# A change to a kernel

A Trainium2 kernel in raw Bass. Each change is traced through the code before it is run; then its result is given, and at the end why.

## The inputs

The reference program's inputs, by name, type and shape:

~~~text
x: float32 [8, 256, 256]
ctx_1024: float32 [8, 120, 256]
mask_1x1xSxS2_ik0: int32 [1, 1, 256, 120]
L0_xattn_w_q: float32 [256, 256]
L0_xattn_w_k: float32 [256, 256]
L0_xattn_w_v: float32 [256, 256]
L0_xattn_w_o: float32 [256, 256]
L0_ffn_gate_w: float32 [256, 64]
L0_ffn_shared_gate_w: float32 [256, 1]
L0_ffn_shared_gate_up_w: float32 [256, 1024]
L0_ffn_shared_down_w: float32 [512, 256]
L0_ffn_expert_gate_up_w: float32 [64, 256, 256]
L0_ffn_expert_down_w: float32 [64, 128, 256]
L1_xattn_W_q: float32 [256, 256]
L1_xattn_b_q: float32 [256]
L1_xattn_W_k: float32 [256, 256]
L1_xattn_b_k: float32 [256]
L1_xattn_W_v: float32 [256, 256]
L1_xattn_b_v: float32 [256]
L1_xattn_W_o: float32 [256, 256]
L1_xattn_b_o: float32 [256]
L1_ffn_gate_weight: float32 [32, 256]
L1_ffn_gate_bias: float32 [32]
L1_ffn_w_gate: float32 [32, 256, 128]
L1_ffn_w_up: float32 [32, 256, 128]
L1_ffn_w_down: float32 [32, 128, 256]
L1_ffn_shared_w_gate: float32 [256, 128]
L1_ffn_shared_w_up: float32 [256, 128]
L1_ffn_shared_w_down: float32 [128, 256]
L1_ffn_anchor_w_gate: float32 [16, 256, 64]
L1_ffn_anchor_w_up: float32 [16, 256, 64]
L1_ffn_anchor_w_down: float32 [16, 64, 256]
~~~

## The kernel

This version passes the check below. Parts that the changes do not touch are left out, as marked.

~~~python
import numpy as np
import concourse.bass as bass
from concourse import mybir
from contextlib import ExitStack
F32 = mybir.dt.float32
I32 = mybir.dt.int32
U32 = mybir.dt.uint32
ALU = mybir.AluOpType
ACT = mybir.ActivationFunctionType
AX = mybir.AxisListType
P = 128
D = 256
NT = 16
NB = 8
SK = 120
H = 16
ROW = 280
E0 = 64
CAP = 128
R1 = 32
NA = 16
E1 = R1 + NA
T1 = 128
# ... lines 24 to 26 left out
NEW = 22
EARLY = 3
BIG = 65536.0
SEG = 17
DUM = R1 * SEG
SEG_A = DUM + 1
DUM_A = SEG_A + NA * SEG
BIG1 = 131072.0
OFF = 30000.0
# ... lines 36 to 41 stand in the diff
def constants():
    p = np.arange(P, dtype=np.float32)[:, None]
    j = np.arange(P, dtype=np.float32)[None, :]
    t = np.arange(NT, dtype=np.float32)[None, :, None] * P + p[:, :, None]
    k = np.arange(8, dtype=np.float32)[None, None, :]
    parts = [
        ("ident", (p == j)),
        ("upper", (p < j)),
        ("ones", np.ones((P, P))),
        ("d0", (t * K0 + k - OFF).reshape(P, -1)),
# ... lines 52 to 54 left out
        ("step", np.broadcast_to(np.where(j == 0, -1, P * j)[:, :16], (P, 16))),
        ("nb1", np.broadcast_to(BIG1 - P * (SEG * j + (j >= R1))[:, :E1], (P, E1))),
        ("part", p),
        ("pad", np.full((P, 8), NEG)),
        ("side", np.concatenate([p % 32 < 16, p % 32 >= 16], 1)),
        ("pair", np.broadcast_to((j[:, :64] < 16) | (j[:, :64] >= 48), (P, 64))),
    ]
    at, place, cols = 0, {}, []
    for name, a in parts:
        place[name] = (at, a.shape[1])
# ... lines 65 to 70 stand in the diff
    def wait_ge(self, name, n):
        if n > self.had.get(name, 0):
            self.engine.wait_ge(self.sems[name], n)
            self.had[name] = n
# ... lines 75 to 77 left out
    def up(self):
        self.n += 1
        return self.sem, 1
WNAMES = ["wq0", "wk0", "wv0", "wo0", "wq1", "wk1", "wv1", "wo1"]
SIGNALS = (
    ["l_c", "l_ct", "l_mask", "l_wr0", "l_s0", "l_small", "out"]
    + [f"l_x{i}" for i in range(4)] + ["l_" + n for n in WNAMES]
    + [f"sc{i}" for i in range(6)] + ["z_b0", "z_y0", "z_dum"]
    + [f"ew{i}" for i in range(NEW // 2)] + [f"bx{i}" for i in range(4)] + [f"yt{i}" for i in range(3)]
    + [f"yl{i}" for i in range(3)] + [f"w1_{i}" for i in range(8)] + [f"wa_{i}" for i in range(4)]
    + ["pad_s", "pad_a"] + [f"yf{i}" for i in range(4)] + [f"ya{i}" for i in range(4)]
    + ["p_z", "p_va", "p_set", "p_y", "p_xc"]
    + ["s_kt", "s_tr", "s_q", "s_v", "s_s", "s_t", "s_o", "s_wo", "s_h2t", "s_rt", "s_ps"]
    + ["s_gu", "s_dn", "s_ta", "s_g", "s_t2", "s_y", "s_tot", "s_tab"]
    + ["a_own", "a_kt", "a_ln", "a_ht", "a_q", "a_ex", "a_pt", "a_rc", "a_ln2", "a_h2t", "a_d", "a_sig", "a_ew", "a_sco"]
    + ["a_ss", "a_sl", "a_at", "a_yt"]
    + ["dv", "d_ln", "d_h", "d_v", "d_cap", "d_mx", "d_pt", "d_cx", "d_x", "d_ln2", "d_hr", "d_lg", "d_sn", "d_sel", "d_ps"]
    + ["d_sum", "d_ri", "d_as", "d_add", "d_xt", "d_wc", "d_di", "d_ac", "d_va", "d_kt", "d_bq", "d_xc", "d_tot", "d_pad", "d_cnt"]
    + ["d_tab", "d_te", "d_xf", "d_out"]
)
def build(nc, a, out):
    place = constants()[1]
    ncst = sum(n for _, n in place.values())
    buf0 = nc.dram_tensor("buf0", [E0 * P, ROW], F32)
    buf1 = nc.dram_tensor("buf1", [(DUM_A + 1) * P, ROW], F32)
    yb0 = nc.dram_tensor("yb0", [2048 * K0, D], F32)
    yb1 = nc.dram_tensor("yb1", [2048 * 6, D], F32)
    yba = nc.dram_tensor("yba", [2048, D], F32)
    x_d = a["x"].rearrange("b s d -> (b s) d").rearrange("(n p) d -> p n d", p=P)
    out_d = out.rearrange("b s d -> (b s) d").rearrange("(n p) d -> p n d", p=P)
    with ExitStack() as ctx:
        def sb(name, shape, dt=F32):
            return ctx.enter_context(nc.sbuf_tensor(name, shape, dt))
        PS = ctx.enter_context(nc.psum_tensor("PS", [P, 8, 512], F32))
        C = sb("C", [P, ncst])
        def cst(name):
            o, n = place[name]
            return C[:, o:o + n]
# ... lines 116 to 128 left out
        TE = sb("TE", [P, NTL])
        TI = sb("TI", [P, NTL], I32)
# ... lines 131 to 145 left out
        SUM = sb("SUM", [P, 2, 64])
# ... lines 147 to 156 left out
        Z = sb("Z", [P, ROW])
        TU = sb("TU", [P, NTL], I32)
        PAD = sb("PAD", [P, E1], I32)
        TOT = sb("TOT", [P, E1])
# ... lines 161 to 165 left out
        R = sb("R", [P, NR])
# ... lines 167 to 191 left out
        SM = reg(3 * 960).rearrange("p (s h k) -> p s h k", s=3, h=8)
# ... lines 193 to 198 left out
        SEL = reg(256).rearrange("p (s e) -> p s e", s=4)
# ... lines 200 to 207 left out
        EWR = [R[:, o:o + 768] for o in ring_at]
# ... lines 209 to 211 left out
        W1 = R[:, 0:24576].rearrange("p (e n) -> p e n", e=R1)
        WA = R[:, 24576:28672].rearrange("p (l n) -> p l n", l=NA)
        WD = R[0:64, 28672:32768].rearrange("p (l n) -> p l n", l=NA)
        YF = R[:, 0:NT * 1536].rearrange("p (s n) -> p s n", s=NT)
        YA = R[:, 24576:24576 + NT * D].rearrange("p (s n) -> p s n", s=NT)
        CM3 = SG0R[:, 0:E1 * 16].rearrange("p (e j) -> p e j", j=16)
        PADF = SG0R[:, E1 * 16:E1 * 17]
        sg1 = WS1[:, 0:256].rearrange("p (c n) -> p c n", c=2)
        su1 = WS1[:, 256:512].rearrange("p (c n) -> p c n", c=2)
# ... lines 221 to 226 stand in the diff
        def chunks(name):
            return a[name].rearrange("(c p) n -> p c n", p=P)
# ... lines 229 to 233 left out
        def misc(*key):
            return PS[:, spot[key], 0:256]
# ... lines 236 to 241 left out
        def tr2(e, out_, src):
            e.transpose(out_[:, 0:128], src[:, 0:128], ident)
            return e.transpose(out_[:, 128:256], src[:, 128:256], ident)
        def pause(n):
            for _ in range(n):
                yield
        def step(active):
            for g in list(active):
# ... lines 250 to 256 stand in the diff
                w.wait_ge(f"sc{s}", (n // 6 + 1) * 128 if l == 0 else (3 if s < 4 else 2) * 128 + (n // 6 + 1) * 112)
        def waits_x(w, l, n):
            if l == 0:
                w.wait_ge(f"l_x{n // 4}", 16)
            elif n in (0, 2):
                w.wait_ge("d_xc", n // 2 + 1)
            else:
                w.wait_ge("p_xc", 1 if n == 1 else n - 1)
        def sweep(l, main, prepare, finish, first, behind, each=None):
# ... lines 266 to 283 left out
        def _(e):
            w = Once(e, S)
            def attention(l, behind, ready):
# ... lines 287 to 299 left out
                if l:
                    w.wait_ge("d_xt", E0)
                    w.wait_ge("d_ac", E0)
# ... lines 303 to 384 left out
                def finish(n, active):
# ... lines 386 to 393 left out
                    mm(e, bank("wo", n, sem="d_x", n=16 * l + n + 1), pairs).then_inc(S["s_wo"], 1)
                    yield from pause(16)
                    w.wait_ge("d_hr", 16 * l + n + 1)
                    tr2(e, bank("h2t", n, sem="a_h2t", n=16 * l + n + 1), HR[:, n % 6, 0:D]).then_inc(S["s_h2t"], 1)
# ... lines 398 to 404 left out
                        yield from pause(18)
                    else:
# ... lines 407 to 413 stand in the diff
                        w.wait_ge("d_sum", 17 + n)
                    elif n:
                        w.wait_ge("d_sum", n)
# ... lines 417 to 419 left out
                    mm(e, m[:, 0:wd], [(upper, SEL[:, s, 0:wd]), (ones, SUM[:, k, 0:wd])]).then_inc(S["s_ps"], 1)
                    done.add(n)
                def main(u, slot):
# ... lines 423 to 425 left out
                    elif slot == 2 and 0 <= v < NU:
                        turn(v, 0)
                    elif slot == 3:
# ... lines 429 to 431 left out
                            scores(u + 1)
                done = set()
# ... lines 434 to 440 stand in the diff
                    yield from pause(8)
                    w.wait_ge("d_cnt", 4)
                    bank("tab", sem="d_tab", n=1)
                    m = PS[:, spot[1, "tab"], :]
                    for o, col in ((0, 3), (NTL, 2)):
                        e.matmul(m[:, o:o + T1], CNT[:, col:col + 1].broadcast_to([P, P]), ident, start=True, stop=True)
                        x = e.matmul(m[:, o + T1:o + NTL], CNT[:, col + 4:col + 5].broadcast_to([P, P]), ident[:, 0:TA],
# ... lines 448 to 450 left out
            def shared(l, nchunk, gate, up, down, ready, groups):
                k = nchunk * groups[0]
                for g in groups:
# ... lines 454 to 468 left out
                    for i in range(nchunk):
                        ws = k % 2
                        if k > 1:
                            w.wait_ge("d_as", 16 * l + k - 1)
# ... lines 473 to 476 left out
                    for j in range(4):
                        n, bk = 4 * g + j, (4, 6)[j % 2]
                        w.wait_ge("d_as", 16 * l + k)
                        if n > 1:
                            w.wait_ge("d_add", 16 * l + n - 1)
                        mm(e, PS[:, bk, 0:256],
                           [(AS_[:, (z0 + i) % 4, j * P:j * P + P], down(i)) for i in range(nchunk)]).then_inc(S["s_dn"], 1)
# ... lines 484 to 488 left out
            def turn_rows(i):
                j = i if i < E0 else i - E0
                w.wait_ge(f"bx{j % 4}", 16 * ((0 if i < E0 else 16) + j // 4 + 1))
                if j > 1:
                    w.wait_ge("d_xt", i - 1)
                tr2(e, PS[:, j % 2, 0:256], BX[:, j % 4, 0:D]).then_inc(S["s_ta"], 1)
            w.wait_ge("d_as", 4 * EARLY)
            w.wait_ge("d_add", 4 * EARLY)
            w.wait_ge("d_lg", 16)
            w.wait_ge("d_ps", 16)
            for i in range(E0 + 3):
                if i < E0:
                    turn_rows(i)
                if 0 <= i - 1 < E0:
# ... lines 503 to 509 stand in the diff
                        x = mm(e, PS[:, 2 + j % 2, o * P:o * P + P],
                               [(EWR[s][:, k * 256 + o * P:k * 256 + o * P + P], XT[:, j % 3, k, :]) for k in range(2)])
                    x.then_inc(S["s_g"], 1)
                if 0 <= i - 3 < E0:
                    j = i - 3
                    w.wait_ge("d_ac", j + 1)
                    if j > 1:
                        w.wait_ge("a_yt", j - 1)
                    e.matmul(PS[:, 4 + j % 2, 0:256], AC[:, j % 3, :], EWR[j % NEW][:, 512:768], start=True, stop=True).then_inc(
                        S["s_y"], 1)
            w.wait_ge("d_xt", E0)
            w.wait_ge("d_ac", E0)
# ... lines 522 to 530 left out
            w.wait_ge("d_add", 32)
            w.wait_ge("d_as", 20)
            w.wait_ge("a_sco", 16)
            w.wait_ge("d_cx", 32)
# ... lines 535 to 553 stand in the diff
                                     start=(k == 0), stop=(k == 1))
                    x.then_inc(S["s_g"], 1)
                if 0 <= i - 2 < NTL:
                    j, wd = i - 2, width(i - 2)
                    w.wait_ge("d_ac", E0 + j + 1)
                    if j > 1:
                        w.wait_ge("a_at", j - 1)
                    e.transpose(PS[0:wd, 6 + j % 2, 0:P], AC[:, j % 2, 0:wd], ident).then_inc(S["s_t2"], 1)
                if 0 <= i - 3 < NTL:
                    j, wd = i - 3, width(i - 3)
# ... lines 564 to 570 stand in the diff
        def _(e):
            w = Once(e, S)
            def w_load(i):
                dst, src, sem = (AW1 if i > 3 else AW0)[:, i % 4, :, :], chunks(WNAMES[i]), S["l_" + WNAMES[i]]
                if i % 4 < 3:
                    e.dma_start(dst, src).then_inc(sem, 16)
                else:
                    e.dma_start(dst[:, 0, :], src[:, 0, :]).then_inc(sem, 16)
                    e.dma_start(dst[0:64, 1, :], src[64:P, 1, :]).then_inc(sem, 16)
                    e.dma_start(dst[64:P, 1, :], src[0:64, 1, :]).then_inc(sem, 16)
            def x_load(i):
                e.dma_start(X[:, 4 * i:4 * i + 4, :], x_d[:, 4 * i:4 * i + 4, :]).then_inc(S[f"l_x{i}"], 16)
            e.dma_start(C[:, :], a["cst"]).then_inc(S["l_c"], 16)
# ... lines 584 to 596 left out
            for dst, src in (
                    (BV, a["bv"].partition_broadcast(P)), (BO[:, :], a["bo"].unsqueeze(0)), (BQK[:, :], a["bqk"]),
                    (GB[:, :], a["gbias"].partition_broadcast(P)), (WR1[:, :, :], chunks("gate1")),
                    (sg1, chunks("sg1")), (su1, chunks("su1")), (sd1, a["sd1"])):
# ... lines 601 to 611 stand in the diff
                    w.wait_ge("s_s", 64)
                    w.wait_ge("s_o", 32)
# ... lines 614 to 622 stand in the diff
                if i >= 4:
                    w.wait_ge("s_ta", i - 3)
                    w.wait_ge("d_wc", i - 3)
                e.dma_start(BX[:, i % 4, :], buf0[i * P:i * P + P, :]).then_inc(S[f"bx{i % 4}"], 16)
            for i in range(NT - 6, NT):
# ... lines 628 to 640 left out
            def yl_loads():
                for s in range(3):
                    w.wait_ge(f"yt{s}", 16 * ((E0 - s + 2) // 3))
# ... lines 644 to 651 left out
                waits_x(w, 1, NT - 1)
                w.wait_ge("s_v", 16)
                for g in range(2):
                    w1_load(g)
            yl_loads()
            w.wait_ge("s_wo", 32)
            w.wait_ge("s_o", 64)
            w.wait_ge("s_s", 128)
            for g in range(2, 6):
                w1_load(g)
            def pad(x):
# ... lines 663 to 684 stand in the diff
                else:
                    w.wait_ge("s_ta", E0)
                    w.wait_ge("d_wc", E0)
                e.dma_start(BX[:, i % 4, :], buf1t[bass.ds(r, 1), :, :].rearrange("a p r -> (a p) r")).then_inc(
# ... lines 689 to 698 stand in the diff
                if i < 8:
# ... lines 700 to 711 stand in the diff
                w.wait_ge(f"yt{s}", 16 * ((E0 + NTL - s + 2) // 3))
            for g in range(4):
                e.dma_start(YA[:, 4 * g:4 * g + 4, :], yva[:, 4 * g:4 * g + 4, :]).then_inc(S[f"ya{g}"], 16)
        @block.gpsimd
        def _(e):
            w = Once(e, S)
            e.memset(Z[:, :], 0.0).then_inc(S["p_z"], 1)
            e.memset(VAR, 0.0).then_inc(S["p_va"], 1)
            e.memset(SUM[:, :, :], 0.0).then_inc(S["p_set"], 1)
            e.memset(R8[:, :, :, :], NEG).then_inc(S["p_set"], 1)
            e.memset(GS[:, :, :], NEG).then_inc(S["p_set"], 1)
            def scatter(l, n):
                w.wait_ge("d_ri", 16 * l + n + 1)
# ... lines 725 to 727 left out
                for k in range(K1 if l else K0):
                    keep_pace(l)
                    e.indirect_dma_start(
# ... lines 731 to 733 left out
                        bounds_check=((DUM_A + 1) if l else E0) * P - 1, oob_is_err=False).then_inc(S[f"sc{n % 6}"], 16)
# ... lines 735 to 738 left out
            def keep_pace(l):
                u, slot = at_now
                if 0 <= u < NU:
                    if l == 0:
                        w.wait_ge(("d_cap", "d_cap", "d_mx", "d_mx", "a_ex", "a_ex")[slot], 2 * u + (1, 2, 1, 2, 2, 2)[slot])
                    else:
# ... lines 745 to 751 stand in the diff
                yield
            sweep(0, main, nothing, finish_of(0), None, [])
            def put_back(i, yb, bound):
                w.wait_ge("a_yt", i + 1)
                w.wait_ge("d_di", i + 1)
                j = i if i < E0 else i - E0
                e.indirect_dma_start(
                    out=yb[:, :], out_offset=bass.IndirectOffsetOnAxis(ap=DI[:, j:j + 1].bitcast(U32), axis=0),
                    in_=YT[:, i % 3, :], in_offset=None, bounds_check=bound, oob_is_err=False).then_inc(S[f"yt{i % 3}"], 16)
# ... lines 761 to 763 left out
            def y_add():
                for n in range(NT):
                    if n not in (0, 2):
# ... lines 767 to 769 left out
                        for wd in (512, 256):
                            w.wait_ge("p_y", py.n)
                            e.tensor_tensor(yl[:, 0:wd], yl[:, 0:wd], yl[:, wd:2 * wd], ALU.add).then_inc(*py.up())
                        w.wait_ge("p_y", py.n)
                        w.wait_ge("d_add", 16 if n >= 4 * EARLY else 4 * EARLY)
                        e.tensor_tensor(X[:, n, :], X[:, n, :], yl[:, 0:256], ALU.add).then_inc(S["p_xc"], 1)
                    yield from pause(7)
# ... lines 777 to 783 stand in the diff
            w = Once(e, S)
# ... lines 785 to 787 left out
            for u in (DUM, DUM_A):
                e.dma_start(buf1[u * P:u * P + P, :], Z[:, :]).then_inc(S["z_dum"], 16)
            b0f = buf0.rearrange("a b -> (a b)").rearrange("(p r n) -> p r n", p=P, n=ROW)
            y0f = yb0.rearrange("a b -> (a b)").rearrange("(p r n) -> p r n", p=P, n=D)
            places = [(b0f, r) for r in range(0, 64, 8)] + [(y0f, r) for r in range(0, 128, 8)]
            cleared = [0]
            def clear_one():
                if cleared[0] < len(places):
                    flat, r0 = places[cleared[0]]
                    cleared[0] += 1
                    wd = flat.shape[2]
                    e.dma_start(flat[:, r0:r0 + 8, :], Z[:, 0:wd].unsqueeze(1).broadcast_to([P, 8, wd])).then_inc(
                        S["z_b0" if cleared[0] <= 8 else "z_y0"], 16)
            def attention(l, each, behind, ready):
                for half in range(2):
                    w.wait_ge("s_kt", 4 * l + half + 1)
                    src = PS[:, half, 0:480].rearrange("p (b k) -> p b k", b=4)
                    for side in range(2):
                        dst = KALL[:, 0, 4 * half:4 * half + 4, side, :]
                        if l == 0:
                            w.wait_ge("l_c", 16)
                            e.activation(dst, src, ACT.Copy, scale=cst("side")[:, side:side + 1]).then_inc(S["a_kt"], 1)
                        else:
                            w.wait_ge("d_bq", 2)
                            e.activation(dst, src, ACT.Identity, bias=BKM[:, side:side + 1],
                                         scale=cst("side")[:, side:side + 1]).then_inc(S["a_kt"], 1)
# ... lines 814 to 818 left out
                def prepare(b):
# ... lines 820 to 824 left out
                    for i in range(2):
# ... lines 826 to 828 left out
                        e.copy(HT[:, s, :, i * P:i * P + P], two(misc(l, "ht", 2 * b + i))).then_inc(S["a_ht"], 1)
# ... lines 830 to 842 left out
                def exps(u, half):
                    z = u % 3
                    src = SM[:, z, 4 * half:4 * half + 4, :] if l == 0 else ps_scores(u, half)
# ... lines 846 to 911 left out
            def shared(l, nchunk, ready, groups):
                k = nchunk * groups[0]
                for g in groups:
                    while any(4 * g + j not in ready for j in range(4)):
                        yield
                    for i in range(nchunk):
# ... lines 918 to 920 left out
                        if k > 1:
                            w.wait_ge("d_as", (0, 16)[l] + k - 1)
# ... lines 923 to 930 left out
            def yt_out(i):
                j = i if i < E0 else i - E0
                w.wait_ge("s_y", i + 1)
                w.wait_ge("d_wc", i + 1)
                if i > 2:
                    w.wait_ge(f"yt{i % 3}", 16 * (i // 3))
                e.activation(YT[:, i % 3, :], PS[:, 4 + j % 2, 0:256], ACT.Copy, scale=WC[:, j % 8:j % 8 + 1]).then_inc(
                    S["a_yt"], 1)
            for i in range(E0 + 3):
                if 0 <= i - 1 < E0:
                    j = i - 1
                    w.wait_ge("s_g", j + 1)
                    if j > 1:
                        w.wait_ge("d_ac", j - 1)
# ... lines 945 to 951 left out
            attention(1, None, [shared(1, 1, ready1, range(4))], ready1)
            def pad(x):
# ... lines 954 to 983 stand in the diff
                    if j > 1:
                        w.wait_ge("d_ac", E0 + j - 1)
                    e.activation(SL[:, j % 2, 0:wd], PS[:, 2 + j % 2, 0:wd], ACT.Silu).then_inc(S["a_sl"], 1)
                if 0 <= i - 2 < NTL:
                    j, wd = i - 2, width(i - 2)
                    w.wait_ge("s_t2", j + 1)
                    if j > 1:
                        w.wait_ge("s_y", E0 + j - 1)
                    e.copy(AT[0:wd, j % 2, :], PS[0:wd, 6 + j % 2, 0:P]).then_inc(S["a_at"], 1)
# ... lines 993 to 999 left out
        def _(e):
# ... lines 1001 to 1010 left out
            def attention(l, route, rows, first, behind, ready, xc):
                for half in range(2):
                    w.wait_ge("s_kt", 4 * l + half + 3)
                    src = PS[:, 2 + half, 0:480].rearrange("p (b k) -> p b k", b=4)
                    for side in range(2):
                        dst, keep = KALL[:, 1, 4 * half:4 * half + 4, side, :], cst("side")[:, side:side + 1]
                        if l == 0:
                            e.tensor_scalar(dst, src, keep, None, ALU.mult).then_inc(S["d_kt"], 1)
                        else:
                            e.tensor_scalar(dst, src, BQK[:, 3:4], keep, ALU.add, ALU.mult).then_inc(S["d_kt"], 1)
# ... lines 1021 to 1089 left out
                def divide(n):
# ... lines 1091 to 1093 left out
                    if n > 1:
                        w.wait_ge("s_wo", 16 * l + n - 1)
                    e.tensor_tensor(CXT[:, s, :, :], two(PS[:, 6, 0:256]), two(RCT[:, s, :]), ALU.mult).then_inc(S["d_cx"], 1)
                def finish(n, active):
                    gs = 2 + n % 2
                    yield from pause(5)
                    w.wait_ge("s_wo", 16 * l + n + 1)
                    e.tensor_tensor(X[:, n, :], misc(l, "wo", n), X[:, n, :], ALU.add).then_inc(S["d_x"], 1)
# ... lines 1102 to 1106 left out
                    e.tensor_scalar(HR[:, n % 6, 0:D], X[:, n, :], MV[:, gs, 0, 0:1], NW[:, gs, 1, 0:1],
                                    ALU.subtract, ALU.mult).then_inc(S["d_hr"], 1)
                    yield from pause(8)
# ... lines 1110 to 1116 stand in the diff
                    if slot == 0 and here:
                        cap(u, 0) if l == 0 else highest(u, 0)
                    elif slot == 1 and here and l == 0:
                        cap(u, 1)
                    elif slot == 2 and here:
                        highest(u, 0 if l == 0 else 1)
                    elif slot == 3 and here and l == 0:
                        highest(u, 1)
                    elif slot == 4:
# ... lines 1126 to 1130 left out
            def shared(l, nchunk, ready, add, groups):
                k = nchunk * groups[0]
                for g in groups:
                    while any(4 * g + j not in ready for j in range(4)):
                        yield
                    for i in range(nchunk):
# ... lines 1137 to 1142 left out
                        e.tensor_tensor(AS_[:, z, :], SS_[:, ws, :], PS[:, 2 * ws + 1, :], ALU.mult).then_inc(S["d_as"], 1)
# ... lines 1144 to 1171 left out
                e.tensor_tensor(SEL[:, s, :], RP[:, s, :], LG[:, s, :], ALU.not_equal).then_inc(S["d_sel"], 1)
# ... lines 1173 to 1196 left out
                e.tensor_tensor(SUM[:, 1 - k, :], SUM[:, k, :], SEL[:, s, :], ALU.add).then_inc(S["d_sum"], 1)
# ... lines 1198 to 1207 left out
                e.tensor_scalar(RI[:, n % 6, :], K8[:, s, :], -1.0, BIG, ALU.mult, ALU.add).then_inc(S["d_ri"], 1)
# ... lines 1209 to 1217 left out
            e.tensor_scalar(BQK[:, 0:2], BQK[:, 0:2], 0.25, None, ALU.mult).then_inc(S["d_bq"], 1)
# ... lines 1219 to 1221 left out
            def matches(i, scalar):
                j = i if i < E0 else i - E0
                ids, dd, ww = (BX[:, j % 4, o:o + 8] for o in (256, 264, 272))
                e.scalar_tensor_tensor(out=JK[:, j % 2, 0, :], in0=ids, scalar=scalar, in1=dd, op0=ALU.is_equal, op1=ALU.mult,
                                       accum_out=DF[:, j % 4:j % 4 + 1]).then_inc(*dv.up())
                t = dv.n
                if j > 7:
                    w.wait_ge("a_yt", i - 7)
                e.scalar_tensor_tensor(out=JK[:, j % 2, 1, :], in0=ids, scalar=scalar, in1=ww, op0=ALU.is_equal, op1=ALU.mult,
                                       accum_out=WC[:, j % 8:j % 8 + 1]).then_inc(S["d_wc"], 1)
                w.wait_ge("dv", t)
                e.tensor_scalar(DI[:, j:j + 1], DF[:, j % 4:j % 4 + 1], OFF, None, ALU.add).then_inc(S["d_di"], 1)
# ... lines 1234 to 1238 left out
                e.tensor_copy(XT[:, j % 3, :, :], two(PS[:, j % 2, 0:256])).then_inc(S["d_xt"], 1)
# ... lines 1240 to 1251 left out
                    e.tensor_tensor(AC[:, j % 3, :], SL[:, j % 2, :], PS[:, 2 + j % 2, P:2 * P], ALU.mult).then_inc(S["d_ac"], 1)
# ... lines 1253 to 1265 left out
                        e.tensor_tensor(X[:, n, :], X[:, n, :], yl[:, 0:256], ALU.add).then_inc(S["d_xc"], 1)
                    xc.add(n)
                    yield from pause(7)
            def route1(n):
# ... lines 1270 to 1274 left out
                e.tensor_copy(mk[:, R1:40], cst("pad")[:, 0:8]).then_inc(*dv.up())
# ... lines 1276 to 1343 left out
                e.tensor_tensor(SEL[:, s, 0:R1], RP[:, s, 16:16 + R1], mk[:, 0:R1], ALU.not_equal).then_inc(*dv.up())
# ... lines 1345 to 1349 left out
                e.tensor_tensor(eq, idf[:, 0:6].unsqueeze(2).broadcast_to([P, 6, R1]),
                                cst("iota")[:, 0:R1].unsqueeze(1).broadcast_to([P, 6, R1]), ALU.is_equal).then_inc(*dv.up())
                t = dv.n
                yield
                w.wait_ge("dv", tc2)
# ... lines 1355 to 1360 stand in the diff
                yield
                w.wait_ge("dv", t)
# ... lines 1363 to 1376 left out
                e.reciprocal(SC1[:, s, 2:3], SC1[:, s, 1:2]).then_inc(*dv.up())
                t = dv.n
# ... lines 1379 to 1392 stand in the diff
                t = dv.n
                yield
                w.wait_ge("dv", t)
                e.max(K8[:, s, :], KEY[:, s, 0:E1]).then_inc(*dv.up())
# ... lines 1397 to 1399 left out
                e.tensor_scalar(RI[:, n % 6, :], K8[:, s, :], -1.0, BIG1, ALU.mult, ALU.add).then_inc(S["d_ri"], 1)
                pos_done.add(n)
            def add1(n, bank):
                e.tensor_tensor(X[:, n, :], PS[:, bank, 0:256], X[:, n, :], ALU.add).then_inc(S["d_add"], 1)
# ... lines 1404 to 1418 stand in the diff
                w.wait_ge("dv", dv.n)
                e.tensor_reduce(TIL[:, :], CM3, AX.X, ALU.add).then_inc(*dv.up())
                yield
                w.wait_ge("dv", dv.n)
                two_ = ((slice(0, R1), R1 - 1, 0, DUM), (slice(R1, E1), NA - 1, SEG_A, DUM_A))
                for es, top, lowest, dummy in two_:
                    e.tensor_tensor_scan(CUM[:, es], ones[:, 0:es.stop - es.start], TIL[:, es], 0.0, ALU.mult, ALU.add).then_inc(
# ... lines 1426 to 1428 left out
                w.wait_ge("d_pad", 1)
                part = cst("part")
                for i, (es, top, lowest, dummy) in enumerate(two_):
                    c = CNT[:, 4 * i:4 * i + 4]
                    e.tensor_scalar(CMP[:, es], CUM[:, es], part, 0.0, ALU.is_le, ALU.add, accum_out=c[:, 0:1]).then_inc(*dv.up())
# ... lines 1434 to 1437 left out
                for i, (es, top, lowest, dummy) in enumerate(two_):
                    c = CNT[:, 4 * i:4 * i + 4]
                    e.tensor_scalar(c[:, 2:3], c[:, 0:1], float(SEG), c[:, 1:2], ALU.mult, ALU.subtract).then_inc(*dv.up())
# ... lines 1441 to 1443 left out
                    e.tensor_scalar(c[:, 2:3], c[:, 2:3], float(dummy), None, ALU.min).then_inc(S["d_cnt"], 1)
                    e.tensor_scalar(c[:, 3:4], c[:, 0:1], float(top), None, ALU.min).then_inc(S["d_cnt"], 1)
# ... lines 1446 to 1448 left out
                e.tensor_copy(TI[:, :], m[:, 0:NTL]).then_inc(*dv.up())
                e.tensor_copy(TE[:, 0:T1], m[:, 0:T1]).then_inc(*dv.up())
                e.tensor_scalar(TE[:, T1:NTL], m[:, T1:NTL], float(R1), None, ALU.add).then_inc(*dv.up())
                e.tensor_copy(TU[:, :], m[:, NTL:2 * NTL]).then_inc(S["d_tab"], 1)
            combine = y_add()
            for _ in shared(0, 4, ready0, add0, range(EARLY, 4)):
                next(combine, None)
            ready1 = set()
# ... lines 1457 to 1463 stand in the diff
                w.wait_ge("d_add", 32)
                e.tensor_tensor(X[:, n, :], X[:, n, :], yl[:, 512:768], ALU.add).then_inc(*dv.up())
                e.tensor_tensor(yl[:, 0:256], yl[:, 0:256], yl[:, 256:512], ALU.add).then_inc(*dv.up())
                w.wait_ge("dv", dv.n)
                e.tensor_tensor(X[:, n, :], X[:, n, :], yl[:, 0:256], ALU.add).then_inc(S["d_xf"], 1)
            w.wait_ge("d_tab", 1)
            for i in range(NTL + 3):
# ... lines 1471 to 1477 stand in the diff
                    if j > 1:
# ... lines 1479 to 1494 stand in the diff
    g = {k: np.asarray(v) for k, v in inputs.items()}
    c = np.ascontiguousarray
    arrays = {
        "x": g["x"],
        "cst": constants()[0],
        "ctxT": c(g["ctx_1024"].reshape(NB * SK, D).T),
        "mask": c(g["mask_1x1xSxS2_ik0"].reshape(256, SK)),
# ... lines 1502 to 1504 left out
        "wv1": g["L1_xattn_W_v"], "wo1": g["L1_xattn_W_o"],
        "bqk": np.concatenate([g["L1_xattn_b_q"].reshape(2, P).T, g["L1_xattn_b_k"].reshape(2, P).T], 1),
# ... lines 1507 to 1517 stand in the diff
    for name, v in arrays.items():
        v = np.ascontiguousarray(v)
        feed["in_" + name] = v
        args[name] = nc.dram_tensor("in_" + name, v.shape, mybir.dt.from_np(v.dtype), kind="ExternalInput").ap()
    out = nc.dram_tensor("out_0", (NB, 256, D), F32, kind="ExternalOutput").ap()
# ... lines 1523 to 1525 left out
~~~

## The check

Each version is built for the chip and then run in the instruction-level simulator with its race detector on. The run must end, and the outputs must be finite and agree with the reference within bounds. A version can fail by a data race, a semaphore race, a deadlock, NaN or inf, wrong values, a read of memory that it has not written, or a refusal by the build. The simulator fills memory that was never written with NaN and refuses most reads of bytes that still belong to an earlier tile. The race detector takes semaphore waits and drains, with what follows from them, as order. Queue order serves between TensorE's matmuls and transposes, except in the row-tile case below; on another engine it does not order a compute instruction's write after an earlier compute instruction's read, whatever the distance. It also counts as data races, when nothing orders them, two engines on one PSUM bank and 32-partition quadrant, reads included; two matmuls from different row tiles of one tiling mode into one bank and quadrant; and two Pool instructions in which different Q7 cores both read or both write the same 16 partitions, the cores being counted from each operand's start partition. A wait on an engine's compute instruction covers its earlier compute instructions. Most reads of SBUF or PSUM bytes last written under another tensor's name are refused, padding included.

## Change 1, to the kernel above

~~~diff
--- before.py
+++ after.py
@@ -36,6 +36,7 @@
 NEG = -3.0e38
 EPS = 1e-5
 NTL = T1 + TA
+AHEAD, EVERY = 48, 4
 NU = 2 * NT
 LEAD = 9
 NR = 33856
@@ -65,6 +66,16 @@
         at += a.shape[1]
         cols.append(np.asarray(a, np.float32))
     return np.ascontiguousarray(np.concatenate(cols, 1)), place
+def tile_order():
+    order, anchors = list(range(AHEAD)), list(range(T1, NTL))
+    for i in range(AHEAD, T1):
+        order.append(i)
+        if (i + 1 - AHEAD) % EVERY == 0:
+            order.append(anchors.pop(0))
+    return order + anchors
+ORDER = tile_order()
+ROUTED = ORDER.index(T1 - 1) + 1
+FIRST_A = ORDER.index(T1)
 class Once:
     def __init__(self, engine, sems):
         self.engine, self.sems, self.had = engine, sems, {}
@@ -221,6 +232,7 @@
         sd1 = WS1[:, 512:768]
         yv0 = yb0.rearrange("(t k) d -> t (k d)", k=K0)
         yv1 = yb1.rearrange("(t k) d -> t (k d)", k=6)
+        yv1p = yv1.rearrange("(n p) m -> p n m", p=P)
         yva = yba.rearrange("(n p) d -> p n d", p=P)
         buf1t = buf1.rearrange("(u p) r -> u p r", p=P)
         S = {name: ctx.enter_context(nc.semaphore(name)) for name in SIGNALS}
@@ -250,7 +262,7 @@
                 if next(g, "end") == "end":
                     active.remove(g)
         def width(i):
-            return P if i < T1 else 64
+            return P if ORDER[i] < T1 else 64
         def scattered(w, l, n):
             if l or n >= 0:
                 s = n % 6
@@ -407,7 +419,7 @@
                         w.wait_ge("l_small", 128)
                         m = bank("rt", n, sem="a_sco", n=n + 1)
                         mm(e, m[:, 0:R1], [(H2T[:, i, n * P:n * P + P], WR1[:, i, :]) for i in range(2)]).then_inc(S["s_rt"], 1)
-                        yield from pause(30)
+                        yield from pause(21)
                     wd = E1 if l else 64
                     w.wait_ge("d_sel", 16 * l + n + 1)
                     if l:
@@ -434,7 +446,6 @@
                 def tables():
                     while NT - 1 not in done:
                         yield
-                    yield from pause(4)
                     w.wait_ge("d_sum", 33)
                     m = bank("tot", sem="d_tot", n=1)
                     mm(e, m[:, 0:E1], [(ones, SUM[:, 0, 0:E1])]).then_inc(S["s_tot"], 1)
@@ -503,7 +514,7 @@
                     j = i - 1
                     s = j % NEW
                     w.wait_ge("d_xt", j + 1)
-                    w.wait_ge(f"ew{s // 2}", 64 * (j // NEW + 1))
+                    w.wait_ge(f"ew{s // 2}", 32 * (j // NEW + 1))
                     if j > 1:
                         w.wait_ge("d_ac", j - 1)
                     for o in range(2):
@@ -535,19 +546,19 @@
             regs = {}
             for i in range(NTL + 3):
                 if i < NTL:
-                    regs[i] = e.value_load(TI[0:1, i:i + 1], min_val=0, max_val=(R1 if i < T1 else NA) - 1)
+                    regs[i] = e.value_load(TI[0:1, ORDER[i]:ORDER[i] + 1], min_val=0, max_val=(R1 if ORDER[i] < T1 else NA) - 1)
                     turn_rows(E0 + i)
                 if 0 <= i - 1 < NTL:
                     j, wd = i - 1, width(i - 1)
                     w.wait_ge("d_xt", E0 + j + 1)
-                    if j < T1:
-                        w.wait_ge(f"w1_{min(j // 4, 7)}", 160 if j // 4 > 5 else 80)
+                    if ORDER[j] < T1:
+                        w.wait_ge(f"w1_{min(ORDER[j] // 4, 7)}", 16)
                     else:
                         for g in range(4):
-                            w.wait_ge(f"wa_{g}", 80)
+                            w.wait_ge(f"wa_{g}", 32)
                     if j > 1:
                         w.wait_ge("d_ac", E0 + j - 1)
-                    src = W1 if j < T1 else WA
+                    src = W1 if ORDER[j] < T1 else WA
                     for k in range(2):
                         x = e.matmul(PS[:, 2 + j % 2, 0:2 * wd], XT[:, j % 3, k, :],
                                      src[:, bass.ds(regs[j], 1), k * 2 * wd:(k + 1) * 2 * wd].rearrange("p a n -> p (a n)"),
@@ -564,7 +575,7 @@
                     w.wait_ge("a_at", j + 1)
                     if j > 1:
                         w.wait_ge("a_yt", E0 + j - 1)
-                    src = W1[:, bass.ds(regs[j], 1), 512:768] if j < T1 else WD[:, bass.ds(regs[j], 1), :]
+                    src = W1[:, bass.ds(regs[j], 1), 512:768] if ORDER[j] < T1 else WD[:, bass.ds(regs[j], 1), :]
                     e.matmul(PS[:, 4 + j % 2, 0:256], AT[0:wd, j % 2, :], src.rearrange("p a n -> p (a n)"),
                              start=True, stop=True).then_inc(S["s_y"], 1)
         @block.sync
@@ -601,11 +612,7 @@
                 e.dma_start(dst, src).then_inc(S["l_small"], 16)
             def w1_load(g):
                 es = slice(4 * g, 4 * g + 4)
-                for k in range(2):
-                    for o, nm in enumerate(("w1g", "w1u")):
-                        e.dma_start(W1[:, es, k * 256 + o * P:k * 256 + o * P + P],
-                                    a[nm][es, k * P:k * P + P, :].rearrange("e p n -> p e n")).then_inc(S[f"w1_{g}"], 16)
-                e.dma_start(W1[:, es, 512:768], a["w1d"][es].rearrange("e p n -> p e n")).then_inc(S[f"w1_{g}"], 16)
+                e.dma_start(W1[:, es, :], a["w1"][:, es, :]).then_inc(S[f"w1_{g}"], 16)
             def e0_load(i):
                 s = i % NEW
                 if 5 <= i < NEW:
@@ -614,9 +621,7 @@
                     w.wait_ge("s_wo", 16)
                 if i >= NEW:
                     w.wait_ge("s_y", i - NEW + 1)
-                e.dma_start(EWR[s][:, 0:512].rearrange("p (c n) -> p c n", c=2),
-                            a["egu"][i].rearrange("(c p) n -> p c n", p=P)).then_inc(S[f"ew{s // 2}"], 16)
-                e.dma_start(EWR[s][:, 512:768], a["ed"][i]).then_inc(S[f"ew{s // 2}"], 16)
+                e.dma_start(EWR[s], a["ew"][i]).then_inc(S[f"ew{s // 2}"], 16)
             for i in range(NEW):
                 e0_load(i)
             def bx0_load(i):
@@ -663,22 +668,23 @@
                 w.wait_ge("d_pad", 1)
                 r = e.value_load(PAD[0:1, x:x + 1], min_val=0, max_val=DUM_A * P)
                 e.dma_start(buf1[bass.ds(r, P), :], Z[:, :]).then_inc(S["pad_s"], 16)
-            for x in range(16):
+            for x in range(0, 16, 2):
                 pad(x)
             def bx1_load(i):
                 w.wait_ge("d_tab", 1)
-                r = e.value_load(TU[0:1, i:i + 1], min_val=0, max_val=DUM_A)
+                r = e.value_load(TU[0:1, ORDER[i]:ORDER[i] + 1], min_val=0, max_val=DUM_A)
                 if i == 0:
                     for n in range(NT - 6, NT):
                         scattered(w, 1, n)
                     w.wait_ge("z_dum", 32)
                 if i < 16:
+                    w.wait_ge("pad_s", 16 * 8)
+                    w.wait_ge("pad_a", 16 * 8)
+                elif i == 16:
                     w.wait_ge("pad_s", 16 * 16)
-                elif i == 16:
-                    w.wait_ge("pad_s", 16 * 24)
-                    w.wait_ge("pad_a", 16 * 8)
-                elif i == T1:
-                    w.wait_ge("pad_s", 16 * 40)
+                    w.wait_ge("pad_a", 16 * 16)
+                elif i == FIRST_A:
+                    w.wait_ge("pad_s", 16 * 32)
                 if i >= 4:
                     w.wait_ge("s_ta", E0 + i - 3)
                     w.wait_ge("d_wc", E0 + i - 3)
@@ -689,10 +695,10 @@
                     S[f"bx{i % 4}"], 16)
             def yf_load(n):
                 if n == 0:
-                    w.wait_ge("s_y", E0 + T1)
+                    w.wait_ge("s_y", E0 + ROUTED)
                     for s in range(3):
-                        w.wait_ge(f"yt{s}", 16 * ((E0 + T1 - s + 2) // 3))
-                e.dma_start(YF[:, n, :], yv1[n * P:n * P + P, :]).then_inc(S[f"yf{n % 4}"], 16)
+                        w.wait_ge(f"yt{s}", 16 * ((E0 + ROUTED - s + 2) // 3))
+                e.dma_start(YF[:, 2 * n:2 * n + 2, :], yv1p[:, 2 * n:2 * n + 2, :]).then_inc(S[f"yf{n % 4}"], 16)
             for i in range(4):
                 bx1_load(i)
             for i in range(NTL + 3):
@@ -700,12 +706,12 @@
                     pad(16 + 2 * i)
                 if i + 4 < NTL:
                     bx1_load(i + 4)
-                if 32 <= i < 48:
-                    pad(i)
-                n = (i - T1 - 4) // 2
-                if i - T1 - 4 >= 0 and i % 2 == 0 and n < NT:
+                if 10 <= i < 26:
+                    pad(22 + i)
+                n = i - ROUTED - 3
+                if 0 <= n < NB:
                     if n >= 4:
-                        w.wait_ge("d_xf", n - 3)
+                        w.wait_ge("d_xf", 2 * (n - 3))
                     yf_load(n)
             w.wait_ge("s_y", E0 + NTL)
             for s in range(3):
@@ -745,7 +751,7 @@
                         w.wait_ge(("d_mx", "a_ex", "d_mx", "a_ex", "a_ex", "a_ex")[slot], 64 + 2 * u + (1, 1, 2, 2, 2, 2)[slot])
             def finish_of(l):
                 def finish(n, active):
-                    yield from pause(59 if l else 57)
+                    yield from pause(53 if l else 57)
                     yield from scatter(l, n)
                 return finish
             def nothing(*_):
@@ -777,7 +783,7 @@
             py = Chain(S["p_y"])
             sweep(1, main, nothing, finish_of(1), y_add(), [])
             for i in range(NTL):
-                yb, bound = (yb1, 2048 * 6 - 1) if i < T1 else (yba, 2047)
+                yb, bound = (yb1, 2048 * 6 - 1) if ORDER[i] < T1 else (yba, 2047)
                 put_back(E0 + i, yb, bound)
         @block.scalar
         def _(e):
@@ -954,30 +960,23 @@
                 w.wait_ge("d_pad", 1)
                 r = e.value_load(PAD[0:1, x:x + 1], min_val=0, max_val=DUM_A * P)
                 e.dma_start(buf1[bass.ds(r, P), :], Z[:, :]).then_inc(S["pad_a"], 16)
-            def w1_load(g, first):
-                es = slice(4 * g + first, 4 * g + first + 2)
-                for k in range(2):
-                    for o, nm in enumerate(("w1g", "w1u")):
-                        e.dma_start(W1[:, es, k * 256 + o * P:k * 256 + o * P + P],
-                                    a[nm][es, k * P:k * P + P, :].rearrange("e p n -> p e n")).then_inc(S[f"w1_{g}"], 16)
-                e.dma_start(W1[:, es, 512:768], a["w1d"][es].rearrange("e p n -> p e n")).then_inc(S[f"w1_{g}"], 16)
+            def w1_load(g):
+                es = slice(4 * g, 4 * g + 4)
+                e.dma_start(W1[:, es, :], a["w1"][:, es, :]).then_inc(S[f"w1_{g}"], 16)
             def wa_load(g):
                 ls = slice(4 * g, 4 * g + 4)
-                for k in range(2):
-                    for o, nm in enumerate(("wag", "wau")):
-                        e.dma_start(WA[:, ls, k * P + o * 64:k * P + o * 64 + 64],
-                                    a[nm][ls, k * P:k * P + P, :].rearrange("l p n -> p l n")).then_inc(S[f"wa_{g}"], 16)
-                e.dma_start(WD[:, ls, :], a["wad"][ls].rearrange("l p n -> p l n")).then_inc(S[f"wa_{g}"], 16)
+                e.dma_start(WA[:, ls, :], a["wa"][:, ls, :]).then_inc(S[f"wa_{g}"], 16)
+                e.dma_start(WD[:, ls, :], a["wd"][:, ls, :]).then_inc(S[f"wa_{g}"], 16)
+            w.wait_ge("s_wo", 32)
+            for x in range(1, 32, 2):
+                pad(x)
             w.wait_ge("d_tab", 1)
-            w.wait_ge("s_wo", 32)
             w.wait_ge("d_ri", 32)
             for i in range(NTL + 3):
-                if i < 16 and i % 2:
-                    pad(16 + i)
-                if i in (0, 3, 6, 9):
-                    w1_load(6 + i // 6, 2 * (i // 3 % 2))
-                if i in (30, 42, 54, 66):
-                    wa_load((i - 30) // 12)
+                if i in (0, 3):
+                    w1_load(6 + i // 3)
+                if i in (28, 32, 36, 40):
+                    wa_load((i - 28) // 4)
                 if 0 <= i - 1 < NTL:
                     j, wd = i - 1, width(i - 1)
                     w.wait_ge("s_g", E0 + j + 1)
@@ -1110,7 +1109,7 @@
                     ready.add(n)
                     yield from pause(4)
                     yield from route(n)
-                    yield from pause(9 if l else 11)
+                    yield from pause(1 if l else 11)
                     yield from rows(n)
                 def main(u, slot):
                     here, v = 0 <= u < NU, u - 1
@@ -1355,6 +1354,10 @@
                 e.tensor_scalar(SEL[:, s, R1:E1], cst("iota")[:, 0:NA], SC1[:, s, 4:5], None, ALU.is_equal).then_inc(
                     S["d_sel"], 1)
                 w.wait_ge("dv", t)
+                w.wait_ge("d_sel", 16 + n + 1)
+                w.wait_ge("d_sum", 17 + n)
+                w.wait_ge("s_ps", 16 + n)
+                e.tensor_tensor(SUM[:, 1 - z, 0:E1], SUM[:, z, 0:E1], SEL[:, s, 0:E1], ALU.add).then_inc(S["d_sum"], 1)
                 e.tensor_tensor(eq, eq, sco.unsqueeze(1).broadcast_to([P, 6, R1]), ALU.mult).then_inc(*dv.up())
                 t = dv.n
                 e.tensor_scalar(idf[:, 6:7], SC1[:, s, 4:5], float(R1), None, ALU.add).then_inc(*dv.up())
@@ -1379,14 +1382,21 @@
                 yield
                 w.wait_ge("dv", t)
                 e.tensor_scalar(hr[:, 272:278], EW8[:, s, 0:6], SC1[:, s, 2:3], 0.2, ALU.mult, ALU.mult).then_inc(*dv.up())
+            def totals():
+                w.wait_ge("s_tot", 1)
+                e.tensor_copy(TOT[:, :], misc(1, "tot")[:, 0:E1]).then_inc(S["d_tot"], 1)
+                w.wait_ge("d_tot", 1)
+                w.wait_ge("s_wo", 32)
+                e.tensor_tensor(PADF[:, :], TOT[:, :], cst("nb1"), ALU.subtract).then_inc(*dv.up())
+                w.wait_ge("dv", dv.n)
+                e.tensor_scalar(PAD[:, :], PADF[:, :], BIG1, None, ALU.add).then_inc(S["d_pad"], 1)
             def rows1(n):
-                s, k = n % 4, n % 2
+                if n == NT - 1:
+                    totals()
+                s = n % 4
                 PO = misc(1, "ps", n)[:, 0:E1]
                 w.wait_ge("s_ps", 16 + n + 1)
                 e.tensor_tensor(T2_[:, s, 0:E1], cst("nb1"), PO, ALU.subtract).then_inc(S["d_ps"], 1)
-                w.wait_ge("d_sum", 17 + n)
-                w.wait_ge("d_sel", 16 + n + 1)
-                e.tensor_tensor(SUM[:, 1 - k, 0:E1], SUM[:, k, 0:E1], SEL[:, s, 0:E1], ALU.add).then_inc(S["d_sum"], 1)
                 yield
                 w.wait_ge("d_ps", 16 + n + 1)
                 e.tensor_tensor(KEY[:, s, 0:E1], SEL[:, s, 0:E1], T2_[:, s, 0:E1], ALU.mult).then_inc(*dv.up())
@@ -1404,15 +1414,6 @@
             def tables():
                 while NT - 1 not in pos_done:
                     yield
-                w.wait_ge("s_tot", 1)
-                e.tensor_copy(TOT[:, :], misc(1, "tot")[:, 0:E1]).then_inc(S["d_tot"], 1)
-                yield
-                w.wait_ge("d_tot", 1)
-                w.wait_ge("s_wo", 32)
-                e.tensor_tensor(PADF[:, :], TOT[:, :], cst("nb1"), ALU.subtract).then_inc(*dv.up())
-                yield
-                w.wait_ge("dv", dv.n)
-                e.tensor_scalar(PAD[:, :], PADF[:, :], BIG1, None, ALU.add).then_inc(S["d_pad"], 1)
                 e.tensor_tensor(CM3, TOT[:, :].unsqueeze(2).broadcast_to([P, E1, 16]),
                                 cst("step").unsqueeze(1).broadcast_to([P, E1, 16]), ALU.is_gt).then_inc(*dv.up())
                 yield
@@ -1457,7 +1458,7 @@
             attention(1, route1, rows1, combine, [shared(1, 1, ready1, add1, range(4)), tables()], ready1, xc)
             def yf_add(n):
                 yl = YF[:, n, :]
-                w.wait_ge(f"yf{n % 4}", 16 * (n // 4 + 1))
+                w.wait_ge(f"yf{n // 2 % 4}", 16 * (n // 8 + 1))
                 e.tensor_tensor(yl[:, 0:768], yl[:, 0:768], yl[:, 768:1536], ALU.add).then_inc(*dv.up())
                 t = dv.n
                 w.wait_ge("dv", t)
@@ -1471,7 +1472,7 @@
                 if i < NTL:
                     xt_copy(E0 + i)
                     w.wait_ge(f"bx{i % 4}", 16 * (16 + i // 4 + 1))
-                    matches(E0 + i, TE[:, i:i + 1])
+                    matches(E0 + i, TE[:, ORDER[i]:ORDER[i] + 1])
                 if 0 <= i - 1 < NTL:
                     j, wd = i - 1, width(i - 1)
                     w.wait_ge("a_sl", E0 + j + 1)
@@ -1479,16 +1480,20 @@
                         w.wait_ge("s_t2", j - 1)
                     e.tensor_tensor(AC[:, j % 2, 0:wd], SL[:, j % 2, 0:wd], PS[:, 2 + j % 2, wd:2 * wd], ALU.mult).then_inc(
                         S["d_ac"], 1)
-                n = (i - T1 - 4) // 2
-                if i - T1 - 4 >= 0 and i % 2 == 0 and 2 <= n < NT:
-                    yf_add(n - 2)
-            for n in range(NT - 2, NT):
+                if ROUTED + 6 <= i:
+                    yf_add(i - ROUTED - 6)
+            for n in range(NTL + 3 - ROUTED - 6, NT):
                 yf_add(n)
             for g in range(4):
                 ns = slice(4 * g, 4 * g + 4)
                 w.wait_ge(f"ya{g}", 16)
                 w.wait_ge("d_xf", 4 * g + 4)
                 e.tensor_tensor(X[:, ns, :], X[:, ns, :], YA[:, ns, :], ALU.add).then_inc(S["d_out"], 1)
+def by_partition(gate, up, down=None):
+    n = gate.shape[0]
+    both = np.stack([gate.reshape(n, 2, P, -1), up.reshape(n, 2, P, -1)], 3)
+    a = both.transpose(2, 0, 1, 3, 4).reshape(P, n, -1)
+    return a if down is None else np.concatenate([a, down.transpose(1, 0, 2)], 2)
 def kernel(**inputs):
     import concourse.bacc as _bacc
     from concourse.bass_utils import run_bass_kernel_spmd as _run
@@ -1507,11 +1512,13 @@
         "bv": g["L1_xattn_b_v"], "bo": g["L1_xattn_b_o"],
         "gate0": np.concatenate([g["L0_ffn_gate_w"], g["L0_ffn_shared_gate_w"]], 1),
         "sgu0": g["L0_ffn_shared_gate_up_w"], "sd0": g["L0_ffn_shared_down_w"],
-        "egu": g["L0_ffn_expert_gate_up_w"], "ed": g["L0_ffn_expert_down_w"],
+        "ew": np.concatenate([g["L0_ffn_expert_gate_up_w"].reshape(E0, 2, P, D).transpose(0, 2, 1, 3).reshape(E0, P, 2 * D),
+                              g["L0_ffn_expert_down_w"]], 2),
         "gate1": c(g["L1_ffn_gate_weight"].T), "gbias": g["L1_ffn_gate_bias"],
-        "w1g": g["L1_ffn_w_gate"], "w1u": g["L1_ffn_w_up"], "w1d": g["L1_ffn_w_down"],
+        "w1": by_partition(g["L1_ffn_w_gate"], g["L1_ffn_w_up"], g["L1_ffn_w_down"]),
         "sg1": g["L1_ffn_shared_w_gate"], "su1": g["L1_ffn_shared_w_up"], "sd1": g["L1_ffn_shared_w_down"],
-        "wag": g["L1_ffn_anchor_w_gate"], "wau": g["L1_ffn_anchor_w_up"], "wad": g["L1_ffn_anchor_w_down"],
+        "wa": by_partition(g["L1_ffn_anchor_w_gate"], g["L1_ffn_anchor_w_up"]),
+        "wd": c(g["L1_ffn_anchor_w_down"].transpose(1, 0, 2)),
     }
     nc = _bacc.Bacc("TRN2", target_bir_lowering=False, num_devices=1)
     feed, args = {}, {}
~~~

### Trace

1. The diff in order.
- Constants `AHEAD, EVERY`, `tile_order()`, `ORDER`, `ROUTED`, `FIRST_A`: order of the layer-1 tiles.
- `yv1p`: a view of `yb1`. `width` goes through `ORDER`.
- Tensor engine: pauses 30 to 21, and `pause(4)` before the `tot` matmul goes. `ew` threshold 64 to 32. `regs`, `w1_`, `wa_` waits and W1/WA/WD choice go through `ORDER`.
- Sync: `w1_load` and `e0_load` become one DMA each. Pads 0..14 even only, new `pad_s`/`pad_a` thresholds. `yf_load` takes two row blocks. Anchor pads move to trips 10..25.
- Pool: pause 59 to 53, bound by `ORDER`.
- Scalar: `w1_load` and `wa_load` fused and moved; sixteen odd pads in one burst.
- Vector: pause 9 to 1; `SUM` update moves into `route1`; `totals()` moves into `rows1(15)`; `yf_add` schedule; `TE` column by `ORDER`.
- Host: `by_partition`, `ew`, `w1`, `wa`, `wd`.

2. `tile_order`. TA is defined on a left-out line. The tile counts suggest 2048*6/128 + 32 = 128 = T1, and likewise 16 + 16 = 32 for TA, giving NTL = 160. The order starts 0..47, then 48, 49, 50, 51, 128, 52 and so on. Twenty anchors are popped by i = 127 and twelve follow. `ORDER.index(127)` = 127 + 19 = 146, so ROUTED = 147, and FIRST_A = 52. Length is 160 with every tile once.

3. Do the fused weight layouts match? `by_partition` stacks gate and up on axis 3 of (n, 2, P, 2, width), then transposes to (P, n, 2, 2, width). A row is k, gate/up, column. The matmul reads `k * 2 * wd:(k + 1) * 2 * wd`, wd = 128 or 64. With down it is 512 + 256 = 768, as `W1[:, es, :]` needs. `wa` is 256 wide and `wd` is (64, 16, 256), as WA and WD are. `ew` is [P, 768] per expert with chunk 0 first. These agree.

4. Weight semaphores. Each `w1_g` now gets one DMA, 16, and the reader waits 16. `wa_g` gets two, 32, reader 32. `ew` pair: two slots, 16 each, reader waits 32 per round. `e0_load(22)` waits `s_y` 1, which follows the first pair's wait, so the next round cannot fill the first count. Anchor weights are issued at Scalar trips 28, 32, 36 and 40, before `s_g` of tile 52 is waited on at trip 53. No cycle there.

5. `SUM` on Vector. PE for row n reads `SUM[:, k]` after `d_sum` 17+n. The moved update waits `s_ps` 16+n, so the matmul of n-1, which read the half now overwritten, has finished. `z` is set on a left-out line; n % 2 fits. For n = 0: `d_sum` 17, then 18. For n = 15 it gives 33, as `tables` on PE waits. Whether the pauses keep PE and Vector from a cross wait turns on generator lines left out; the printed lines show no cycle.

6. `totals()` in `rows1(15)` waits `s_tot` 1. PE issues that matmul once 15 is in `done`, after `d_sum` 33, which Vector has already issued in `route1(15)`. Whether an intervening PE instruction needs later Vector work is not visible. PADF is still written only after `s_wo` 32.

7. `yf_load`. n = i - 150, so trips 150..157 give 0..7. `yf_load(0)` waits `s_y` 64+147: every routed read of W1 is over, and YF covers columns 0..24575, exactly W1. The `yt` counts 71, 70, 70 sum to 211. Could later scatters fill these? `yt_out` waits for the earlier scatter of its slot before refilling it, so no. `yf_load(4)` waits `d_xf` 2, raised by `yf_add(1)` on Vector trip 154; sync has then loaded tile 158. `yf_load(7)` waits 8, from trip 160, all tiles loaded. Vector adds 0..9 in the loop and 10..15 after. Semaphore `yf{n // 2 % 4}` at `16 * (n // 8 + 1)` matches. Closed.

8. Which pads does an early tile need? `step` begins with -1, so each expert has at least one tile and tile i has expert at most i. Tiles below 16 need pads 0..15: even ones from sync, odd 1..15 from Scalar. The count of eight each is right as a number.

9. Does `pad_a` 128 name those eight? Before, Scalar issued eight pads altogether and the wait took the full total. Now it runs `for x in range(1, 32, 2): pad(x)`: sixteen DMAs, all `.then_inc(S["pad_a"], 16)`. Inside `pad` the only wait is `d_pad` 1, met once. Nothing holds pad 17 until pads 1..15 have landed. Sync meanwhile runs `w.wait_ge("pad_a", 16 * 8)` in `bx1_load(0)`. Up to sixteen pads may be in flight, final value 256, and any increments that sum to 128 release the wait. The Trainium skill's DMA page says completion is not FIFO per issuing engine and warns that two in-flight DMAs sharing one semaphore can pass a threshold before the earlier has landed. So pad 15 may be missing while parts of 17..31 fill the count.

10. Could other waits order this? `bx1_load(0)` also waits for `scattered`, `z_dum` and `pad_s` 128. None depends on a Scalar pad. Scalar's `d_tab` wait comes after its loop. The suspicion stands, and with it the read of `buf1` rows that pad 15 zeroes is unordered.

11. `pad_s`. Sync issues eight, and waits 128 before the ninth: exact. At loop trip 12 `bx1_load(16)` waits 256. By then 8 + 8 pads are issued, plus `pad(22 + i)` at trips 10 and 11, which are pads 32 and 33. Eighteen increments of 16 have then been issued against a threshold of sixteen, so this may be a second ambiguous wait. Before, the anchor pads began at trip 32, after that wait. `bx1_load(52)` at trip 48 waits 512, the full total: exact.

12. Weighing. Layouts, tile order and the YF path hold. The `pad_a` wait at half of an unthrottled burst is ambiguous structurally, in `bx1_load(0)`. A data race on `buf1` is the consequence of the same fault, but the wait itself is met first. A cross-engine stall from the retuned pauses is only possible. The forecast is a semaphore race.

Verdict before the run: it fails with a semaphore race (chance of passing: 8 in 100).

### Result

The version failed with a semaphore race.

~~~text
SemaphoreRace: SP (I-10540) waits for semaphore $162 pad_a >= 128, which can be met by Activation (I-17683) (incremented it to 16), Activation (I-17697) (incremented it to 32), Activation (I-17711) (incremented it to 48), Activation (I-17725) (incremented it to 64), Activation (I-17739) (incremented it to 80), Activation (I-17753) (incremented it to 96), Activation (I-17767) (incremented it to 112), Activation (I-17781) (incremented it to 128) and also by Activation (I-17711) (incremented it to 48), Activation (I-17725) (incremented it to 64), Activation (I-17739) (incremented it to 80), Activation (I-17753) (incremented it to 96), Activation (I-17767) (incremented it to 112), Activation (I-17781) (incremented it to 128), Activation (I-17795) (incremented it to 144), Activation (I-17809) (incremented it to 160): on hardware the wait may pass after either.
~~~

## Trying a fix

Step 9 found this: SP's `pad_a >= 128` in `bx1_load(0)` can be met by Activation's increments to 16..128, or by those to 48..160, with the first two missing. Step 11's `pad_s` 256 wait, with pads 32 and 33 already issued, may be the same slip.

~~~diff
--- before.py
+++ after.py
@@ -707,6 +707,6 @@
                 if i + 4 < NTL:
                     bx1_load(i + 4)
-                if 10 <= i < 26:
-                    pad(22 + i)
+                if 12 <= i < 28:
+                    pad(20 + i)
                 n = i - ROUTED - 3
                 if 0 <= n < NB:
@@ -970,4 +970,6 @@
             w.wait_ge("s_wo", 32)
             for x in range(1, 32, 2):
+                if x == 17:
+                    w.wait_ge("pad_a", 16 * 8)
                 pad(x)
             w.wait_ge("d_tab", 1)
~~~

Scalar's wait before pad 17 orders the second eight increments after the first eight, so 128 names pads 1..15. On sync, pad 32 now follows `bx1_load(16)` in trip 12, so 256 names sixteen pads; pads 32..47 end at trip 27, before the 512 wait at trip 48. Neither wait depends on later work. The risk left is a fault hidden until now, such as a stall around `totals()` or the shortened pauses. Chance of passing: 77 in 100.

The patched version passed the check.

The pass confirms the `pad_a` diagnosis; the patched version was not run on a chip. The wait before pad 17 cures that fault and gives up keeping all sixteen Scalar pads in flight. SP waiting for 256 in `bx1_load(0)` would also do. The `pad_s` hunk is not proven by a run: the message names `pad_a` alone, and the two hunks were run only together. It starts the anchor pads two trips later.

## Why change 1 failed

A wait for a count of whole increments names them if every other one is ordered after the wait or after the increments it counted. Here neither holds, as the message shows. Before the change, Scalar issued eight pads in all, so 128 was the full total. The Trainium skill's DMA page agrees that two in-flight DMAs on one semaphore can fill each other's count; a chip could thus load `buf1` rows before their padding is zeroed (not run).

The trace in hindsight. The forecast was right; step 9 decided it, with step 10 excluding other waits. Step 11's second ambiguous wait is only a suspicion: pads 32 and 33 are issued before the 256 wait, and no wait on `pad_s` orders their increments after those of the even pads 16..30. SP's `s_ta` waits cover tile loads issued after the even pads 16..30 on the same queue, which speaks against it. No run shows a second race. Step 2 inferred TA from left-out lines; steps 5 and 6 left generator ordering open, and the pass settles both for the simulator.

To carry over. When DMAs formerly spread over a loop are issued in one burst on one semaphore, compare each wait's threshold with everything issued that could already count. A partial threshold is safe if each later DMA's increment is ordered after the wait or after the increments that the wait is meant to count.
